# A change to a kernel

A Trainium2 kernel in raw Bass. Each change is traced through the code before it is run; then its result is given, and at the end why.

## The inputs

The reference program's inputs, by name, type and shape:

~~~text
L0_attn_x: float32 [2, 1024, 128]
L0_attn_w_qkv: float32 [384, 128]
L0_attn_w_out: float32 [128, 128]
L0_attn_b_out: float32 [128]
L0_ffn_Wg: float32 [128, 8]
L0_ffn_w1: float32 [128, 512]
L0_ffn_w2: float32 [512, 128]
L1_attn_in_proj_w: float32 [512, 128]
L1_attn_in_proj_b: float32 [512]
L1_attn_conv_w: float32 [256, 1, 4]
L1_attn_conv_b: float32 [256]
L1_attn_x_proj_w: float32 [40, 256]
L1_attn_dt_proj_w: float32 [256, 8]
L1_attn_dt_proj_b: float32 [256]
L1_attn_A_log: float32 [256, 16]
L1_attn_D_param: float32 [256]
L1_attn_out_proj_w: float32 [128, 256]
L1_attn_out_proj_b: float32 [128]
L1_ffn_w_up: float32 [512, 128]
L1_ffn_w_down: float32 [128, 512]
~~~

## The kernel

This version passes the check below. Parts that the changes do not touch are left out, as marked.

~~~python
from contextlib import ExitStack
import concourse.bass as bass
from concourse import mybir
F32 = mybir.dt.float32
BF16 = mybir.dt.bfloat16
ALU = mybir.AluOpType
ACT = mybir.ActivationFunctionType
AX = mybir.AxisListType
P = 128
CH = 512
TPC = CH // P
LN_EPS = 1e-5
# ... lines 13 to 19 stand in the diff
    T = B * L
    NT = T // P
    NC = T // CH
    TPB = L // P
    E = Wg.shape[1]
    DFF = w1.shape[1]
    KB = DFF // P
    H, HD, WIN = 16, 8, 64
    JG = 4
    HPG = H // JG
    DI = in_wT.shape[1] // 2
    HV = DI // P
    DC = conv_w.shape[1]
    NS = A_log.shape[1]
    RK = dt_wT.shape[0]
    KS3 = 3 * 2 * NS
    x_src = x_in.rearrange("b (t p) d -> p (b t) d", p=P)
    x_dst = out.rearrange("b (t p) d -> p (b t) d", p=P)
    with ExitStack() as ctx:
        def sb(name, shape, dt=F32):
            return ctx.enter_context(nc.sbuf_tensor(name, shape, dt))
        def sem(name):
            return ctx.enter_context(nc.semaphore(name))
# ... lines 43 to 49 left out
        wup = sb("wup", [P, DFF])
        wdn = sb("wdn", [P, KB, P])
# ... lines 52 to 57 left out
        alog = sb("alog", [P, HV * NS])
        aneg = sb("aneg", [P, HV * NS])
        dpar = sb("dpar", [P, HV])
        wop = sb("wop", [P, HV, P])
        bop = sb("bop", [1, TPC, P])
        ident = sb("ident", [P, P])
# ... lines 64 to 69 stand in the diff
        lneps = sb("lneps", [P, TPC])
        zeros = sb("zeros", [P, TPC])
# ... lines 72 to 81 left out
        xn, xT = xnT[:, 0:CH], xnT[:, CH:2 * CH]
# ... lines 83 to 85 left out
        def home(at, *dims):
            size = 1
            for d in dims:
                size *= d
            names = "abcd"[:len(dims)]
            flat = shared[:, at:at + size]
            if len(dims) == 1:
                return flat
            return flat.rearrange(f"p ({' '.join(names)}) -> p {' '.join(names)}", **dict(zip(names, dims)))
# ... lines 95 to 100 stand in the diff
        gz = sb("gz", [P, 8, TPC])
        g12 = sb("g12", [P, TPC, 2])
        gn = sb("gn", [P, TPC, 2])
        gs = sb("gs", [P, TPC])
        asum = sb("asum", [P, 2])
        thr = sb("thr", [P, 4])
# ... lines 107 to 112 left out
        xb = home(7680, 2, HV, DC - 1 + CH)
# ... lines 114 to 123 left out
        xw = spare[:, 2304:2304 + 2 * (64 + CH)].rearrange("p (c n) -> p c n", c=2)
# ... lines 125 to 132 left out
        c_dram = nc.dram_tensor("c_rows", [B, 2 * NS, L], F32, kind="Internal")
        bk01 = ctx.enter_context(nc.psum_tensor("bk01", [P, 1024], F32))
        bk2345 = ctx.enter_context(nc.psum_tensor("bk2345", [P, 2048], F32))
# ... lines 136 to 151 stand in the diff
        out_done = sem("out_done")
        def layer_norm_semaphores(name, ternary=False):
            return {
                "stats": sem(name + "_stats"),
                "ln_step": sem(name + "_lnstep"),
                "nscale": sem(name + "_nscale") if ternary else None,
                "veps": sem(name + "_veps"),
                "rstd": sem(name + "_rstd"),
                "xn": sem(name + "_xn"),
                "xpose": sem(name + "_xpose"),
            }
        class Ffn:
            def __init__(self, name, ternary, w_up, w_down, func):
                self.ternary, self.w_up, self.w_down, self.func = ternary, w_up, w_down, func
                self.ln = layer_norm_semaphores(name, ternary)
                self.xn, self.xpose = self.ln["xn"], self.ln["xpose"]
                self.xT = sem(name + "_xT")
                self.up = sem(name + "_up")
                self.h = sem(name + "_h")
                self.gstep = sem(name + "_gstep")
                self.down = sem(name + "_down")
# ... lines 173 to 178 stand in the diff
                else:
                    self.logit = sem(name + "_logit")
                    self.topd = sem(name + "_topd")
                    self.tope = sem(name + "_tope")
                    self.scale = sem(name + "_scale")
        moe0 = Ffn("moe0", False, w1s, w2s, ACT.Relu)
        moe1 = Ffn("moe1", False, w1s, w2s, ACT.Relu)
        ter0 = Ffn("ter0", True, wup, wdn, ACT.Gelu)
        ter1 = Ffn("ter1", True, wup, wdn, ACT.Gelu)
        at = {k: sem("at_" + k) for k in (
            "full", "free", "s", "max", "sub", "p", "pt", "pts", "pv", "rden", "cx", "cxt", "cxs", "op", "xupd")} | layer_norm_semaphores("at")
        m1 = {k: sem("m1_" + k) for k in (
            "xT", "proj", "xb", "cstep", "conv", "u", "g")} | layer_norm_semaphores("m1")
        m2 = {k: sem("m2_" + k) for k in (
            "xp", "xd", "bc", "hi", "rest", "mid", "s3", "c_out", "dt", "abs", "e", "w", "ln",
            "t", "s", "delta", "du", "B", "dBu", "dBup", "dA", "scan", "hC", "open", "sum", "y", "yg", "op", "xupd")}
        c_rep = [sem(f"c_rep{q}") for q in range(3)]
        b_rep = [sem(f"b_rep{q}") for q in range(2)]
        def xs(tok0, n):
            return x[:, bass.ds(tok0, n)]
# ... lines 199 to 202 left out
        def stepper(eng, s, base):
            count = [0]
            def link(ins):
                count[0] += 1
                ins.then_inc(s, 1)
                eng.wait_ge(s, base + count[0])
            return link
        LN_DVE = {False: 1, True: 4}
        def ln_stats(dve, r, idx, tok0, nt, ternary):
            link = stepper(dve, r["ln_step"], idx * LN_DVE[ternary])
            for i in range(nt):
                last = nc.vector.bn_stats(stats[:, i, :], xs(tok0 + i * D, D))
            link(last)
            carry_wait_vector()
            for i in range(nt):
                last = nc.vector.bn_aggr(mv[:, i, :], stats[:, i, :])
            last.then_inc(r["stats"], 1)
        def ln_apply(dve, r, idx, tok0, nt, ternary):
            dve.wait_ge(r["rstd"], idx + 1)
            scale = powers[:, 0:nt]
            if ternary:
                link = stepper(dve, r["ln_step"], idx * LN_DVE[ternary] + 1)
                link(nc.vector.tensor_tensor(rr[:, 0:nt], powers[:, TPC:TPC + nt], powers[:, 0:nt], ALU.mult))
                carry_wait_vector()
                nc.vector.tensor_scalar(rr[:, 0:nt], rr[:, 0:nt], RMS_EPS, None, ALU.add).then_inc(r["ln_step"], 1)
                dve.wait_ge(r["ln_step"], idx * LN_DVE[ternary] + 3)
                nc.vector.reciprocal(sd[:, 0:nt], rr[:, 0:nt]).then_inc(r["ln_step"], 1)
                dve.wait_ge(r["ln_step"], idx * LN_DVE[ternary] + 4)
                scale = nscale[:, 0:nt]
                nc.vector.tensor_tensor(scale, powers[:, 0:nt], sd[:, 0:nt], ALU.mult).then_inc(r["nscale"], 1)
                dve.wait_ge(r["nscale"], idx + 1)
            if not isinstance(idx, int) or idx > 0:
                dve.wait_ge(r["xpose"], idx)
            for i in range(nt):
                last = nc.vector.tensor_scalar(xn[:, i * D:(i + 1) * D], xs(tok0 + i * D, D), mv[:, i, 0:1],
                                               scale[:, i:i + 1], ALU.subtract, ALU.mult)
            last.then_inc(r["xn"], 1)
        def ln_pool(pool, r, idx, nt, ternary):
            pool.wait_ge(r["stats"], idx + 1)
            last = nc.gpsimd.tensor_tensor(veps[:, 0:nt], mv[:, 0:nt, 1], lneps[:, 0:nt], ALU.add)
            n = nt
            if ternary:
                last = nc.gpsimd.tensor_tensor(veps[:, TPC:2 * TPC], mv[:, :, 1], zeros[:, 0:TPC], ALU.add)
                n = 2 * TPC
# ... lines 247 to 257 stand in the diff
                link(last)
                nc.vector.tensor_tensor(topd[:, :, :], top[:, :, :], top[:, :, 0:1].to_broadcast([P, TPC, 8]),
                                        ALU.subtract).then_inc(f.topd, 1)
                dve.wait_ge(f.tope, c + 1)
# ... lines 262 to 269 left out
                link(nc.vector.tensor_tensor(gn[:, :, :], g12[:, :, :],
                                             gz[:, 4, :].rearrange("p (i o) -> p i o", o=1).to_broadcast([P, TPC, 2]),
                                             ALU.mult))
# ... lines 273 to 279 stand in the diff
                link(nc.vector.reciprocal(gs[:, :], gz[:, 2, :]))
            def update(c):
                dve.wait_ge(f.down, c + 1)
                if not f.ternary:
# ... lines 284 to 342 stand in the diff
                    last.then_inc(f.logit, 1)
                for k in range(KB):
# ... lines 345 to 407 stand in the diff
                    dve.wait_ge(at["s"], t + 1)
                nc.vector.tensor_reduce(smax[:, j * HPG:(j + 1) * HPG], s3d, AX.X, ALU.max).then_inc(at["max"], 1)
                dve.wait_ge(at["max"], t * JG + j + 1)
                m = smax[:, j * HPG:(j + 1) * HPG].rearrange("p (a o) -> p a o", o=1).to_broadcast([P, HPG, P])
                if t > 0:
                    dve.wait_ge(at["pt"], t * JG - JG + j + 1)
                nc.vector.tensor_tensor(ssub[:, j, :].rearrange("p (a k) -> p a k", a=HPG), s3d, m,
                                        ALU.subtract).then_inc(at["sub"], 1)
            def context(t):
                dve.wait_ge(at["pv"], t * JG + JG)
# ... lines 418 to 421 left out
                nc.vector.tensor_tensor(cx[:, :, :], psO[:, :, 0:HD],
                                        rden[:, :].rearrange("p (h o) -> p h o", o=1).to_broadcast([P, H, HD]),
                                        ALU.mult).then_inc(at["cx"], 1)
# ... lines 425 to 433 stand in the diff
                if t > 0:
                    context(t - 1)
                soften(t, 1)
                if t > 0:
                    update(t - 1)
# ... lines 439 to 457 stand in the diff
            def project_q(c):
                pe.wait_ge(at["free"], 5 * c + 1)
                nc.tensor.matmul(psQ, wqkv[:, 0:P], xw[:, c % 2, 64:64 + CH], start=True, stop=True
                                 ).then_inc(at["full"], 1)
            def project_k(c):
                pe.wait_ge(at["free"], 5 * c + 2)
                nc.tensor.matmul(psQ, wqkv[:, P:2 * P], xw[:, c % 2, 64:64 + CH], start=True, stop=True
                                 ).then_inc(at["full"], 1)
            def project_v(c, p):
                pe.wait_ge(at["free"], 5 * c + 3 + p)
                for n in range(4):
                    at_ = (4 * p + n) * 64
# ... lines 470 to 472 left out
            def mask_scores(t, j):
                if t > 0:
                    pe.wait_ge(at["sub"], t * JG - JG + j + 1)
                first = int(t % TPB == 0)
# ... lines 477 to 512 left out
            def context_t(t):
                pe.wait_ge(at["cx"], t + 1)
                nc.tensor.transpose(psX, cx[:, :, :].rearrange("p h e -> p (h e)"), ident[:, :]).then_inc(at["cxt"], 1)
            def project(t):
# ... lines 517 to 525 stand in the diff
            project_v(0, 0)
            project_v(0, 1)
            for t in range(NT):
# ... lines 529 to 549 left out
                if t + 1 < NT:
                    for j in range(JG):
                        mask_scores(t + 1, j)
                    scores(t + 1)
# ... lines 554 to 559 stand in the diff
            def take_x(c):
                if c % (NC // B) > 0:
                    act.wait_ge(at["free"], 5 * c - 4)
                    nc.scalar.copy(xw[:, c % 2, 0:64], xw[:, 1 - c % 2, CH:CH + 64])
                act.wait_ge(at["xpose"], c + 1)
                nc.scalar.copy(xw[:, c % 2, 64:64 + CH], psQ).then_inc(at["free"], 1)
# ... lines 566 to 580 left out
            def probs(t, j):
                act.wait_ge(at["sub"], t * JG + j + 1)
                nc.scalar.activation(ssub[:, j, :], ssub[:, j, :], ACT.Exp).then_inc(at["p"], 1)
            def probs_t(t, j):
                act.wait_ge(at["pt"], t * JG + j + 1)
                if t * JG + j >= 2:
                    act.wait_ge(at["pv"], t * JG + j - 1)
                nc.scalar.copy(pT[:, j % 2, :], psPT[j % 2]).then_inc(at["pts"], 1)
            def copy_ctx(t):
                act.wait_ge(at["cxt"], t + 1)
# ... lines 591 to 597 stand in the diff
            take_v(0, 1)
            for t in range(NT):
# ... lines 600 to 617 left out
                if ahead and i == 1:
# ... lines 619 to 637 stand in the diff
                        if k == 0:
                            last = nc.vector.tensor_scalar(cacc[:, h, :], src, cw[:, h, k:k + 1], cb[:, h:h + 1],
                                                           ALU.mult, ALU.add)
                        else:
                            last = nc.vector.scalar_tensor_tensor(out=cacc[:, h, :], in0=src, scalar=cw[:, h, k:k + 1],
                                                                  in1=cacc[:, h, :], op0=ALU.mult, op1=ALU.add)
# ... lines 644 to 680 stand in the diff
                    act.wait_ge(m1["proj"], c * PROJ + h + 1)
                    nc.scalar.activation(xb[:, r, h, DC - 1:], bank[h][:, :], ACT.Identity,
                                         bias=bin_[:, h:h + 1]).then_inc(m1["xb"], 1)
                act.wait_ge(m1["proj"], (c + 1) * PROJ)
                for h in range(HV):
                    i = nc.scalar.activation(g[:, h, bass.ds(c * CH, CH)], bank[HV + h][:, :], ACT.Silu,
# ... lines 687 to 704 stand in the diff
        dA = [bk45, bk67]
        ring = hst + hC + dBu
        POOL_EVERY = 4
        def ssm2_vector(dve):
            for i, (b, h) in enumerate(UNITS):
                e, w, ln, t = ring[4 * (i % 2)], ring[4 * (i % 2) + 1], ring[4 * (i % 2) + 2], ring[4 * (i % 2) + 3]
# ... lines 711 to 733 left out
            for k in range(STEPS):
# ... lines 735 to 743 left out
                nc.vector.tensor_tensor_scan(hst[k % 3][:, :], dA[k % 2][:, :], dBu[k % 3][:, :], 0.0,
                                             ALU.mult, ALU.add).then_inc(m2["scan"], 1)
            dve.wait_ge(m2["sum"], STEPS)
            last_b, last_h = UNITS[-1]
            nc.vector.tensor_tensor(g[:, last_h, last_b * L:(last_b + 1) * L], bk01[:, :],
                                    g[:, last_h, last_b * L:(last_b + 1) * L], ALU.mult).then_inc(m2["yg"], 1)
# ... lines 750 to 755 stand in the diff
                pool.wait_ge(m2["hi"], b + 1)
# ... lines 757 to 775 left out
            def gate(i):
                b, h = UNITS[i]
                pool.wait_ge(m2["y"], i + 1)
                nc.gpsimd.tensor_tensor(g[:, h, b * L:(b + 1) * L], ysb[:, :], g[:, h, b * L:(b + 1) * L], ALU.mult
                                        ).then_inc(m2["yg"], 1)
# ... lines 781 to 788 left out
            for k in range(STEPS):
# ... lines 790 to 798 left out
                if i > 0 and n == 5:
                    gate(i - 1)
# ... lines 801 to 807 stand in the diff
                        last = nc.tensor.matmul(dA[b][0:KS3 + RK, r * CH:(r + 1) * CH], wx[:, h, :],
                                                u[:, h, b * L + r * CH:b * L + (r + 1) * CH],
                                                start=(h == 0), stop=(h == HV - 1))
# ... lines 811 to 873 left out
        def ssm2_scalar(act):
            nc.scalar.preload_act_table_set("natural_log_exp_and_others")
            for b in range(B):
# ... lines 877 to 882 left out
                for h in range(HV):
                    i = b * HV + h
                    e, w, ln = ring[4 * (i % 2)], ring[4 * (i % 2) + 1], ring[4 * (i % 2) + 2]
# ... lines 886 to 899 left out
            for k in range(STEPS):
# ... lines 901 to 905 left out
                else:
                    act.wait_ge(m2["bc"], B)
                    act.wait_ge(m2["hi"], B)
                nc.scalar.activation(dA[k % 2][:, :], delta[:, i, :], ACT.Exp,
# ... lines 910 to 936 stand in the diff
        loads = [
            (wqkv[:, :], w_qkvT), (wo[:, :], w_outT), (bo[:, :], b_out.rearrange("(o n) -> o n", o=1)),
            (wup[:, :], upT), (wdn[:, :, :], downT.rearrange("(k p) n -> p k n", p=P)),
# ... lines 940 to 949 left out
        loads.append((wx[:, :, KS3:KS3 + RK], xpv[:, :, 0:RK]))
        block = ctx.enter_context(nc.Block())
        @block.sync
# ... lines 953 to 963 stand in the diff
            for q in range(STEPS // 4):
                i = q // 4
                b = UNITS[i][0]
                if i % HV == 0 and q % 4 == 0:
                    sp.wait_ge(m2["c_out"], 16 * B)
                if q >= 3:
                    sp.wait_ge(m2["hC"], 4 * (q - 3) + 4)
                group = c_dram[b, NS + q % 4 * 4:NS + q % 4 * 4 + 4, :].rearrange("(o n) l -> o n l", o=1)
                sp.dma_start(crep[:, q % 3 * 4:q % 3 * 4 + 4, :], group.to_broadcast([P, 4, L])).then_inc(c_rep[q % 3], 16)
                if i % HV == 0 and q % 2 == 0 and q % 4 < 4:
                    half_ = q % 4 // 2
                    if b > 0:
                        sp.wait_ge(m2["dBup"], (i - 1) * 4 + 2 * half_ + 2)
# ... lines 977 to 983 stand in the diff
        @block.gpsimd
        def _(pool):
            link = stepper(pool, set_pool_step, 0)
# ... lines 987 to 993 left out
            link(nc.gpsimd.memset(zeros[:, :], 0.0))
# ... lines 995 to 1001 stand in the diff
            for j in range(JG):
# ... lines 1003 to 1010 left out
            link(nc.gpsimd.memset(mask1[0:64, 1, 0:64], MASKED))
# ... lines 1012 to 1020 stand in the diff
                select(sel[:, :, :], ALU.not_equal, 1.0, -2 * NS * r, [[-1, NS], [0, P]], 1)
# ... lines 1022 to 1076 stand in the diff
    from concourse import mybir as _mybir
    from concourse.bass_utils import run_bass_kernel_spmd as _run
# ... lines 1079 to 1084 left out
    conv = plain("L1_attn_conv_w")
# ... lines 1086 to 1104 left out
~~~

## The check

Each version is built for the chip and then run in the instruction-level simulator with its race detector on. The run must end, and the outputs must be finite and agree with the reference within bounds. A version can fail by a data race, a semaphore race, a deadlock, NaN or inf, wrong values, a read of memory that it has not written, or a refusal by the build. The simulator fills memory that was never written with NaN and refuses most reads of bytes that still belong to an earlier tile. The race detector takes semaphore waits and drains, with what follows from them, as order. Queue order serves between TensorE's matmuls and transposes, except in the row-tile case below; on another engine it does not order a compute instruction's write after an earlier compute instruction's read, whatever the distance. It also counts as data races, when nothing orders them, two engines on one PSUM bank and 32-partition quadrant, reads included; two matmuls from different row tiles of one tiling mode into one bank and quadrant; and two Pool instructions in which different Q7 cores both read or both write the same 16 partitions, the cores being counted from each operand's start partition. A wait on an engine's compute instruction covers its earlier compute instructions. Most reads of SBUF or PSUM bytes last written under another tensor's name are refused, padding included.

## Change 1, to the kernel above

~~~diff
--- before.py
+++ after.py
@@ -13,7 +13,6 @@
 RMS_EPS = 1e-8
 F32_EPS = 1.1920928955078125e-07
 MASKED = -1.0e30
-FREE = 2
 def macaron_kernel(nc, x_in, w_qkvT, w_outT, b_out, Wg, w1, w2, in_wT, in_b, conv_w, conv_b,
                    xp_wT, dt_wT, dt_b, A_log, D_param, op_wT, op_b, upT, downT, out):
     B, L, D = x_in.shape
@@ -64,6 +63,7 @@
         identb = sb("identb", [P, P], BF16)
         ones = sb("ones", [P, P])
         qmask = sb("qmask", [P, HPG])
+        quarter = sb("quarter", [P, 1])
         sel = sb("sel", [KS3, NS, P], BF16)
         diagD = sb("diagD", [P, HV, P])
         half = sb("half", [P, H])
@@ -95,6 +95,7 @@
         hT = home(0, KB, CH)
         hsq = home(2048, KB, CH)
         aw = home(4096, DFF)
+        ssum = home(7104, CH)
         top = sb("top", [P, TPC, 8])
         topd = sb("topd", [P, TPC, 8])
         tope = sb("tope", [P, TPC, 8])
@@ -136,16 +137,17 @@
         bk23, bk45 = bk2345[:, 0:1024], bk2345[:, 1024:2048]
         bank = [bk01[:, 0:512], bk01[:, 512:1024], bk23[:, 0:512], bk23[:, 512:1024]]
         bk67 = ctx.enter_context(nc.psum_tensor("bk67", [P, 1024], F32))
-        psT, psD = bk45[:, 0:512], bk45[:, 512:1024]
+        psT, bank5 = bk45[:, 0:512], bk45[:, 512:1024]
         psG, psQ = bk67[:, 0:512], bk67[:, 512:1024]
+        psD = [psQ, bank5]
         w_in = sem("w_in")
-        x_inp = sem("x_inp")
+        x_inp = [sem(f"x_inp{c}") for c in range(NC)]
         w_moe = sem("w_moe")
         set_pool = sem("set_pool")
         set_attn = sem("set_attn")
         set_ssm = sem("set_ssm")
+        set_front = sem("set_front")
         set_pool_step = sem("set_pool_step")
-        set_pe = sem("set_pe")
         set_act = sem("set_act")
         set_dve = sem("set_dve")
         set_dve_step = sem("set_dve_step")
@@ -173,6 +175,8 @@
                 self.xupd = sem(name + "_xupd")
                 if ternary:
                     self.hsq = sem(name + "_hsq")
+                    self.sq = sem(name + "_sq")
+                    self.ssum = sem(name + "_ssum")
                     self.ssq = sem(name + "_ssq")
                     self.gsum = sem(name + "_gsum")
                     self.rms = sem(name + "_rms")
@@ -247,11 +251,43 @@
             last.then_inc(r["veps"], 1)
             pool.wait_ge(r["veps"], idx + 1)
             nc.gpsimd.tensor_tensor(powers[:, 0:n], veps[:, 0:n], lnpow[:, 0:n], ALU.pow).then_inc(r["rstd"], 1)
-        def ffn_vector(dve, f, before, count):
-            dve.wait_ge(before, count)
+        class Norm:
+            def __init__(self, r, ternary, ready, before):
+                self.r, self.ternary, self.ready, self.before = r, ternary, ready, before
+            def first(self, dve, c):
+                dve.wait_ge(*self.ready(c))
+                ln_stats(dve, self.r, c, c * CH, TPC, self.ternary)
+            def second(self, dve, c):
+                if c == 0 and self.before:
+                    dve.wait_ge(*self.before)
+                ln_apply(dve, self.r, c, c * CH, TPC, self.ternary)
+            def root(self, pool, c):
+                ln_pool(pool, self.r, c, TPC, self.ternary)
+        n_moe0 = Norm(moe0.ln, False, lambda c: (x_inp[c], 16), None)
+        n_at = Norm(at, False, lambda c: (moe0.xupd, c + 1), (moe0.xpose, NC))
+        n_moe1 = Norm(moe1.ln, False, lambda c: (at["xupd"], TPC * (c + 1)), (at["xpose"], NC))
+        n_ter0 = Norm(ter0.ln, True, lambda c: (moe1.xupd, c + 1), (moe1.xpose, NC))
+        n_m1 = Norm(m1, False, lambda c: (ter0.xupd, c + 1), (ter0.xpose, NC))
+        n_ter1 = Norm(ter1.ln, True, lambda c: (m2["xupd"], c * CH // L + 1), (m1["xpose"], NC))
+        def lead(dve, n):
+            n.first(dve, 0)
+            n.second(dve, 0)
+            n.first(dve, 1)
+        def advance(dve, n, following, c):
+            if c + 1 < NC:
+                n.second(dve, c + 1)
+            elif following:
+                following.second(dve, 0)
+            if c + 2 < NC:
+                n.first(dve, c + 2)
+            elif following:
+                following.first(dve, c + 2 - NC)
+        def ffn_vector(dve, f, n, following):
             def gate(c):
                 link = stepper(dve, f.gstep, c * 8)
                 dve.wait_ge(f.logit, c + 1)
+                if f is moe0 and c == 2:
+                    thresholds(dve)
                 carry_wait_vector()
                 for i in range(TPC):
                     last = nc.vector.max(top[:, i, :], psG[:, i * 8:(i + 1) * 8])
@@ -273,7 +309,7 @@
                 nc.vector.tensor_tensor(gs[:, :], gn[:, :, 0], gn[:, :, 1], ALU.add).then_inc(f.scale, 1)
             def rms(c):
                 link = stepper(dve, f.gstep, c * 2)
-                dve.wait_ge(f.ssq, c + 1 + FREE)
+                dve.wait_ge(f.ssq, c + 1)
                 nc.vector.tensor_scalar(gz[:, 0, :], psG[:, 0:TPC], 1.0 / DFF, None, ALU.mult).then_inc(f.gsum, 1)
                 dve.wait_ge(f.rms, c + 1)
                 link(nc.vector.tensor_scalar(gz[:, 2, :], gz[:, 1, :], RMS_EPS, 2.0, ALU.add, ALU.mult))
@@ -284,59 +320,50 @@
                     dve.wait_ge(f.scale, c + 1)
                 for i in range(TPC):
                     at_ = c * CH + i * D
-                    last = nc.vector.scalar_tensor_tensor(out=xs(at_, D), in0=psD[:, i * D:(i + 1) * D],
+                    last = nc.vector.scalar_tensor_tensor(out=xs(at_, D), in0=psD[c % 2][:, i * D:(i + 1) * D],
                                                           scalar=gs[:, i:i + 1], in1=xs(at_, D),
                                                           op0=ALU.mult, op1=ALU.add)
                 last.then_inc(f.xupd, 1)
-            side = rms if f.ternary else gate
-            t_ = f.ternary
-            ln_stats(dve, f.ln, 0, 0, TPC, t_)
-            ln_apply(dve, f.ln, 0, 0, TPC, t_)
-            ln_stats(dve, f.ln, 1, CH, TPC, t_)
-            with dve.Fori(0, NC - 2) as c:
-                ln_apply(dve, f.ln, c + 1, c * CH + CH, TPC, t_)
-                ln_stats(dve, f.ln, c + 2, c * CH + 2 * CH, TPC, t_)
-                side(c)
+            for c in range(NC):
+                advance(dve, n, following, c)
+                if f.ternary:
+                    rms(c)
+                else:
+                    gate(c)
                 update(c)
-            ln_apply(dve, f.ln, NC - 1, (NC - 1) * CH, TPC, t_)
-            for c in range(NC - 2, NC):
-                side(c)
-                update(c)
-        def ffn_pool(pool, f):
-            def squares(c):
-                for k in range(KB):
-                    pool.wait_ge(f.h, c * KB + k + 1)
-                    if not isinstance(c, int) or c > 0:
-                        pool.wait_ge(f.ssq, c + FREE)
-                    nc.gpsimd.tensor_tensor(hsq[:, k, :], hT[:, k, :], hT[:, k, :], ALU.mult).then_inc(f.hsq, 1)
-            def root(c):
-                pool.wait_ge(f.gsum, c + 1)
-                nc.gpsimd.tensor_tensor(gz[:, 1, :], gz[:, 0, :], half[:, 0:TPC], ALU.pow).then_inc(f.rms, 1)
-            ln_pool(pool, f.ln, 0, TPC, f.ternary)
-            ln_pool(pool, f.ln, 1, TPC, f.ternary)
-            with pool.Fori(0, NC - 2) as c:
-                if f.ternary:
-                    squares(c)
-                ln_pool(pool, f.ln, c + 2, TPC, f.ternary)
-                if f.ternary:
-                    root(c)
-            if f.ternary:
-                for c in range(NC - 2, NC):
-                    squares(c)
-                    root(c)
-        def transposes(pe, xn_s, xpose_s, xT_s, idx):
-            pe.wait_ge(xn_s, idx + 1)
-            if not isinstance(idx, int) or idx > 0:
+                if f is moe0 and c == 0:
+                    magnitudes(dve)
+                if f is moe0 and c >= 2:
+                    ternary_weights(dve, c - 2)
+        def ffn_pool(pool, f, c):
+            for k in range(KB):
+                pool.wait_ge(f.h, c * KB + k + 1)
+                if c > 0:
+                    pool.wait_ge(f.sq, c)
+                nc.gpsimd.tensor_tensor(hsq[:, k, :], hT[:, k, :], hT[:, k, :], ALU.mult).then_inc(f.hsq, 1)
+        def ffn_root(pool, f, c):
+            pool.wait_ge(f.gsum, c + 1)
+            nc.gpsimd.tensor_tensor(gz[:, 1, :], gz[:, 0, :], half[:, 0:TPC], ALU.pow).then_inc(f.rms, 1)
+        def transposes(pe, r, xT_s, idx, before=None):
+            pe.wait_ge(r["xn"], idx + 1)
+            if idx > 0:
                 pe.wait_ge(xT_s, idx)
+            elif before:
+                pe.wait_ge(*before)
             for i in range(TPC):
                 last = nc.tensor.transpose(psT[:, i * P:(i + 1) * P], xn[:, i * P:(i + 1) * P], ident[:, :])
-            last.then_inc(xpose_s, 1)
-        def ffn_tensor(pe, f):
+            last.then_inc(r["xpose"], 1)
+        def ffn_tensor(pe, f, following, psG_free, psD_free):
             def up(c):
                 pe.wait_ge(f.xT, c + 1)
                 if not f.ternary:
-                    if not isinstance(c, int) or c > 0:
-                        pe.wait_ge(f.topd, c + FREE)
+                    if c > 0:
+                        pe.wait_ge(f.topd, c)
+                    elif psG_free:
+                        pe.wait_ge(*psG_free)
+                    if f is moe0 and c == 2:
+                        pe.wait_ge(set_dve_step, 1)
+                        nc.tensor.matmul(psG[:, 64:66], ones[:, :], asum[:, :], start=True, stop=True)
                     for i in range(TPC):
                         last = nc.tensor.matmul(psG[:, i * 8:(i + 1) * 8], xT[:, i * P:(i + 1) * P], wg[:, :],
                                                 start=True, stop=True)
@@ -345,63 +372,74 @@
                     nc.tensor.matmul(bank[k][:, :], f.w_up[:, k * P:(k + 1) * P], xT[:, :],
                                      start=True, stop=True).then_inc(f.up, 1)
             def down(c):
-                if not isinstance(c, int) or c > 0:
-                    pe.wait_ge(f.xupd, c + FREE)
+                if c > 1:
+                    pe.wait_ge(f.xupd, c - 1)
+                elif psD_free:
+                    pe.wait_ge(*psD_free(c))
                 for k in range(KB):
                     pe.wait_ge(f.h, c * KB + k + 1)
                     for i in range(TPC):
-                        last = nc.tensor.matmul(psD[:, i * P:(i + 1) * P], hT[:, k, i * P:(i + 1) * P],
+                        last = nc.tensor.matmul(psD[c % 2][:, i * P:(i + 1) * P], hT[:, k, i * P:(i + 1) * P],
                                                 f.w_down[:, k, :], start=(k == 0 and i == 0), stop=(k == KB - 1),
                                                 skip_group_check=True)
                 last.then_inc(f.down, 1)
+            def column_sums(c):
+                if c > 0:
+                    pe.wait_ge(f.gsum, c)
+                elif psG_free:
+                    pe.wait_ge(*psG_free)
+                for k in range(KB):
+                    pe.wait_ge(f.hsq, c * KB + k + 1)
+                    last = nc.tensor.matmul(psG[32 * k:32 * k + 32, :], ones[:, 0:32], hsq[:, k, :],
+                                            start=True, stop=True)
+                last.then_inc(f.sq, 1)
+            def token_sums(c):
+                pe.wait_ge(f.ssum, c + 1)
+                for i in range(TPC):
+                    last = nc.tensor.matmul(psG[:, i:i + 1], ssum[:, i * P:(i + 1) * P], quarter[:, 0:1],
+                                            start=True, stop=True)
+                last.then_inc(f.ssq, 1)
+            for c in range(NC):
+                up(c)
+                if f.ternary and c > 0:
+                    token_sums(c - 1)
+                if c + 1 < NC:
+                    transposes(pe, f.ln, f.xT, c + 1)
+                elif following:
+                    following(pe)
+                down(c)
                 if f.ternary:
-                    for k in range(KB):
-                        pe.wait_ge(f.hsq, c * KB + k + 1)
-                        for i in range(TPC):
-                            last = nc.tensor.matmul(psG[:, i:i + 1], hsq[:, k, i * P:(i + 1) * P], ones[:, 0:1],
-                                                    start=(k == 0 and i == 0), stop=(k == KB - 1),
-                                                    skip_group_check=True)
-                    last.then_inc(f.ssq, 1)
-            transposes(pe, f.xn, f.xpose, f.xT, 0)
-            with pe.Fori(0, NC - 1) as c:
-                up(c)
-                transposes(pe, f.xn, f.xpose, f.xT, c + 1)
-                down(c)
-            up(NC - 1)
-            down(NC - 1)
-        def copy_xT(act, xpose_s, xT_s, used_s, used, idx):
-            act.wait_ge(xpose_s, idx + 1)
-            if not isinstance(idx, int) or idx > 0:
-                act.wait_ge(used_s, used)
+                    column_sums(c)
+            if f.ternary:
+                token_sums(NC - 1)
+        def copy_xT(act, r, xT_s, idx, used):
+            act.wait_ge(r["xpose"], idx + 1)
+            if used:
+                act.wait_ge(*used)
             nc.scalar.copy(xT[:, :], psT).then_inc(xT_s, 1)
-        def ffn_scalar(act, f):
-            def hidden(c):
+        def ffn_scalar(act, f, following):
+            if f.ternary:
+                nc.scalar.preload_act_table(f.func)
+            for c in range(NC):
                 for k in range(KB):
                     act.wait_ge(f.up, c * KB + k + 1)
                     nc.scalar.activation(hT[:, k, :], bank[k][:, :], f.func).then_inc(f.h, 1)
-            def gate(c):
-                act.wait_ge(f.topd, c + 1 + FREE)
-                nc.scalar.activation(tope[:, :, :], topd[:, :, :], ACT.Exp).then_inc(f.tope, 1)
-            if f.ternary:
-                nc.scalar.preload_act_table(f.func)
-            copy_xT(act, f.xpose, f.xT, f.up, 0, 0)
-            with act.Fori(0, NC - 1) as c:
-                hidden(c)
-                copy_xT(act, f.xpose, f.xT, f.up, (c + 1) * KB, c + 1)
-                if not f.ternary:
-                    gate(c)
-            hidden(NC - 1)
-            if not f.ternary:
-                gate(NC - 1)
+                if c + 1 < NC:
+                    copy_xT(act, f.ln, f.xT, c + 1, (f.up, (c + 1) * KB))
+                elif following:
+                    following(act)
+                if f.ternary:
+                    act.wait_ge(f.sq, c + 1)
+                    if c > 0:
+                        act.wait_ge(f.ssq, c)
+                    nc.scalar.copy(ssum[:, :], psG).then_inc(f.ssum, 1)
+                else:
+                    act.wait_ge(f.topd, c + 1)
+                    nc.scalar.activation(tope[:, :, :], topd[:, :, :], ACT.Exp).then_inc(f.tope, 1)
         psO = bk67[:, 0:H * (HD + 1)].rearrange("p (h e) -> p h e", e=HD + 1)
         psP, psX = bk67[:, 160:160 + P], bk67[:, 288:288 + P]
-        psPT = [psT, psD]
+        psPT = [psT, bank5]
         def attn_vector(dve):
-            dve.wait_ge(moe0.xupd, NC + FREE)
-            def ln_first(c):
-                ln_stats(dve, at, c, c * CH, TPC, False)
-            def ln_second(c):
-                ln_apply(dve, at, c, c * CH, TPC, False)
             def soften(t, j):
                 s3d = bank[j][:, :].rearrange("p (a k) -> p a k", a=HPG)
                 if j == 0:
@@ -425,9 +463,6 @@
             def update(t):
                 dve.wait_ge(at["op"], t + 1)
                 nc.vector.tensor_tensor(xs(t * D, D), psP, xs(t * D, D), ALU.add).then_inc(at["xupd"], 1)
-            ln_first(0)
-            ln_second(0)
-            ln_first(1)
             for t in range(NT):
                 c, i = t // TPC, t % TPC
                 soften(t, 0)
@@ -439,19 +474,33 @@
                 soften(t, 2)
                 soften(t, 3)
                 if i == 0 and c + 1 < NC:
-                    ln_second(c + 1)
+                    n_at.second(dve, c + 1)
                 if i == TPC - 1 and c + 2 < NC:
-                    ln_first(c + 2)
+                    n_at.first(dve, c + 2)
+                if t == 2:
+                    scan_weights(dve)
+                if t == NT - 3:
+                    n_moe1.first(dve, 0)
+                if t == NT - 2:
+                    n_moe1.second(dve, 0)
+                if t == NT - 1:
+                    n_moe1.first(dve, 1)
             context(NT - 1)
             update(NT - 1)
-        def attn_pool(pool):
-            with pool.Fori(0, NC) as c:
-                ln_pool(pool, at, c, TPC, False)
+        def transpose_first(pe):
+            pe.wait_ge(at["xn"], 1)
+            pe.wait_ge(moe0.xT, NC)
+            for i in range(TPC):
+                last = nc.tensor.transpose(psT[:, i * P:(i + 1) * P], xn[:, i * P:(i + 1) * P], ident[:, :])
+            last.then_inc(at["xpose"], 1)
+        def take_first(act):
+            act.wait_ge(set_attn, 1)
+            act.wait_ge(at["xpose"], 1)
+            nc.scalar.copy(xw[:, 0, 64:64 + CH], psT).then_inc(at["free"], 1)
         def attn_tensor(pe):
             def transpose_x(c):
                 pe.wait_ge(at["xn"], c + 1)
-                if c > 0:
-                    pe.wait_ge(at["free"], 5 * c)
+                pe.wait_ge(at["free"], 5 * c)
                 for i in range(TPC):
                     last = nc.tensor.transpose(psQ[:, i * P:(i + 1) * P], xn[:, i * P:(i + 1) * P], ident[:, :])
                 last.then_inc(at["xpose"], 1)
@@ -517,9 +566,11 @@
                 pe.wait_ge(at["cxs"], t + 1)
                 nc.tensor.matmul(psP, cxT[:, :], wo[:, :], start=True, stop=False)
                 nc.tensor.matmul(psP, ones[0:1, :], bo[0:1, :], start=False, stop=True).then_inc(at["op"], 1)
-            transpose_x(0)
+            pe.wait_ge(w_in, 16 * len(loads))
+            pe.wait_ge(moe0.xupd, NC - 1)
             project_q(0)
             project_k(0)
+            pe.wait_ge(set_attn, 1)
             for j in range(JG):
                 mask_scores(0, j)
             scores(0)
@@ -554,6 +605,8 @@
                 prob_t(t, 3)
                 values(t, 2)
                 values(t, 3)
+                if t == NT - 1:
+                    transposes(pe, moe1.ln, moe1.xT, 0, (at["pts"], NT * JG - 1))
             context_t(NT - 1)
             project(NT - 1)
         def attn_scalar(act):
@@ -591,7 +644,6 @@
                 if t > 0:
                     act.wait_ge(at["op"], t)
                 nc.scalar.copy(cxT[:, :], psX).then_inc(at["cxs"], 1)
-            take_x(0)
             take_q(0)
             take_k(0)
             take_v(0, 0)
@@ -619,19 +671,19 @@
                     take_q(c + 1)
                 if ahead and i == 2:
                     take_v(c + 1, 0)
+                if t == 0:
+                    act.wait_ge(w_in, 16 * len(loads))
+                    nc.scalar.activation(aneg[:, :], alog[:, :], ACT.Exp).then_inc(set_act, 1)
+            copy_xT(act, moe1.ln, moe1.xT, 0, (moe0.up, NC * KB))
             copy_ctx(NT - 1)
         CPB = L // CH
         PROJ = 2 * HV
         def ssm1_vector(dve):
-            dve.wait_ge(ter0.xupd, NC + FREE)
-            def ln(c):
-                ln_stats(dve, m1, c, c * CH, TPC, False)
-                ln_apply(dve, m1, c, c * CH, TPC, False)
             def conv(c, r):
                 link = stepper(dve, m1["cstep"], c * (DC - 1))
-                dve.wait_ge(m1["xb"], (c + 1) * HV + FREE)
-                if not isinstance(c, int) or c > 0:
-                    dve.wait_ge(m1["u"], c + FREE)
+                dve.wait_ge(m1["xb"], (c + 1) * HV)
+                if c > 0:
+                    dve.wait_ge(m1["u"], c)
                 for k in range(DC):
                     for h in range(HV):
                         src = xb[:, r, h, k:k + CH]
@@ -644,37 +696,26 @@
                     if k < DC - 1:
                         link(last)
                 last.then_inc(m1["conv"], 1)
-            ln(0)
-            with dve.Fori(0, B - 1) as b:
-                for r in range(CPB):
-                    ln(b * CPB + r + 1)
-                    conv(b * CPB + r, r)
-            c0 = (B - 1) * CPB
-            for r in range(CPB):
-                if r < CPB - 1:
-                    ln(c0 + r + 1)
-                conv(c0 + r, r)
-        def ssm1_pool(pool):
-            with pool.Fori(0, NC) as c:
-                ln_pool(pool, m1, c, TPC, False)
+            for c in range(NC):
+                advance(dve, n_m1, None, c)
+                conv(c, c % CPB)
         def ssm1_tensor(pe):
             def proj(c):
                 pe.wait_ge(m1["xT"], c + 1)
-                if not isinstance(c, int) or c > 0:
-                    pe.wait_ge(m1["xb"], c * HV + FREE)
-                    pe.wait_ge(m1["g"], c + FREE)
+                if c > 0:
+                    pe.wait_ge(m1["xb"], c * HV)
+                    pe.wait_ge(m1["g"], c)
                 for k in range(PROJ):
                     nc.tensor.matmul(bank[k][:, :], win[:, k * P:(k + 1) * P], xT[:, :],
                                      start=True, stop=True).then_inc(m1["proj"], 1)
-            transposes(pe, m1["xn"], m1["xpose"], m1["xT"], 0)
-            with pe.Fori(0, NC - 1) as c:
+            for c in range(NC):
                 proj(c)
-                transposes(pe, m1["xn"], m1["xpose"], m1["xT"], c + 1)
-            proj(NC - 1)
+                if c + 1 < NC:
+                    transposes(pe, m1, m1["xT"], c + 1)
         def ssm1_scalar(act):
             def chunk(c, r, last):
                 if r > 0:
-                    act.wait_ge(m1["xb"], c * HV + FREE)
+                    act.wait_ge(m1["xb"], c * HV)
                     for h in range(HV):
                         i = nc.scalar.copy(xb[:, r, h, 0:DC - 1], xb[:, r - 1, h, CH:CH + DC - 1])
                 for h in range(HV):
@@ -687,18 +728,14 @@
                                              bias=bin_[:, HV + h:HV + h + 1])
                 i.then_inc(m1["g"], 1)
                 if not last:
-                    copy_xT(act, m1["xpose"], m1["xT"], m1["proj"], (c + 1) * PROJ, c + 1)
+                    copy_xT(act, m1, m1["xT"], c + 1, (m1["proj"], (c + 1) * PROJ))
                 act.wait_ge(m1["conv"], c + 1)
                 for h in range(HV):
                     i = nc.scalar.activation(u[:, h, bass.ds(c * CH, CH)], cacc[:, h, :], ACT.Silu)
                 i.then_inc(m1["u"], 1)
             nc.scalar.preload_act_table(ACT.Silu)
-            copy_xT(act, m1["xpose"], m1["xT"], m1["proj"], 0, 0)
-            with act.Fori(0, B - 1) as b:
-                for r in range(CPB):
-                    chunk(b * CPB + r, r, False)
-            for r in range(CPB):
-                chunk((B - 1) * CPB + r, r, r == CPB - 1)
+            for c in range(NC):
+                chunk(c, c % CPB, c == NC - 1)
         UNITS = [(b, h) for b in range(B) for h in range(HV)]
         STEPS = len(UNITS) * NS
         z_of = [bk01, bk23]
@@ -750,6 +787,8 @@
             for b in range(B):
                 dve.wait_ge(m2["op"], b + 1)
                 nc.vector.tensor_tensor(xs(b * L, L), dA[b][:, :], xs(b * L, L), ALU.add).then_inc(m2["xupd"], 1)
+                if b == 0:
+                    lead(dve, n_ter1)
         def ssm2_pool(pool):
             for b in range(B):
                 pool.wait_ge(m2["bc"], b + 1)
@@ -801,7 +840,7 @@
                 if 0 < i < len(UNITS) - 1 and n == 8:
                     delta_u(i + 1)
         def ssm2_tensor(pe):
-            pe.wait_ge(m1["u"], NC + FREE)
+            pe.wait_ge(m1["u"], NC)
             for b in range(B):
                 for r in range(CPB):
                     for h in range(HV):
@@ -910,27 +949,28 @@
                                      scale=aneg[:, h * NS + n:h * NS + n + 1]).then_inc(m2["dA"], 1)
                 if i > 0 and n == 4:
                     take_sum(i - 1)
-        def weights_vector(dve):
+        def magnitudes(dve):
             dve.wait_ge(w_in, 16 * len(loads))
             link = stepper(dve, set_dve_step, 0)
             nc.vector.tensor_reduce(asum[:, 0:1], wup[:, :], AX.X, ALU.add, apply_absolute_value=True)
             link(nc.vector.tensor_reduce(asum[:, 1:2], wdn[:, :, :], AX.XY, ALU.add, apply_absolute_value=True))
+        def thresholds(dve):
+            link = stepper(dve, set_dve_step, 1)
+            nc.vector.tensor_scalar(thr[:, 0:2], psG[:, 64:66], 0.5 / (DFF * D), None, ALU.mult)
+            link(nc.vector.tensor_scalar(thr[:, 2:4], psG[:, 64:66], -0.5 / (DFF * D), None, ALU.mult))
+        def ternary_weights(dve, i):
+            link = stepper(dve, set_dve_step, 2 + 3 * i)
+            w = (wup[:, :], wdn[:, :, :].rearrange("p k n -> p (k n)"))[i]
+            link(nc.vector.tensor_scalar(aw[:, :], w, thr[:, i:i + 1], None, ALU.is_gt))
+            link(nc.vector.scalar_tensor_tensor(out=w, in0=w, scalar=thr[:, 2 + i:3 + i], in1=aw[:, :],
+                                                op0=ALU.is_lt, op1=ALU.subtract))
+            link(nc.vector.tensor_scalar(w, w, -1.0, None, ALU.mult))
+        def scan_weights(dve):
             dve.wait_ge(set_act, 1)
             nc.vector.tensor_scalar(aneg[:, :], aneg[:, :], -1.0, None, ALU.mult)
             for h in range(HV):
-                nc.vector.tensor_scalar(diagD[:, h, :], ident[:, :], dpar[:, h:h + 1], None, ALU.mult)
-            dve.wait_ge(set_pe, 1)
-            nc.vector.tensor_scalar(thr[:, 0:2], psG[:, 0:2], 0.5 / (DFF * D), None, ALU.mult)
-            link(nc.vector.tensor_scalar(thr[:, 2:4], psG[:, 0:2], -0.5 / (DFF * D), None, ALU.mult))
-            for i, w in enumerate((wup[:, :], wdn[:, :, :].rearrange("p k n -> p (k n)"))):
-                link(nc.vector.tensor_scalar(aw[:, :], w, thr[:, i:i + 1], None, ALU.is_gt))
-                link(nc.vector.scalar_tensor_tensor(out=w, in0=w, scalar=thr[:, 2 + i:3 + i], in1=aw[:, :],
-                                                    op0=ALU.is_lt, op1=ALU.subtract))
-                last = nc.vector.tensor_scalar(w, w, -1.0, None, ALU.mult)
+                last = nc.vector.tensor_scalar(diagD[:, h, :], ident[:, :], dpar[:, h:h + 1], None, ALU.mult)
             last.then_inc(set_dve, 1)
-        credited = [m1["xb"], m1["u"], m1["g"]]
-        for f in (moe0, moe1, ter0, ter1):
-            credited += [f.xupd, f.ssq if f.ternary else f.topd]
         first_loads = [
             (wg[:, :], Wg), (w1s[:, :], w1), (w2s[:, :, :], w2.rearrange("(k p) n -> p k n", p=P)),
         ]
@@ -953,11 +993,9 @@
         def _(sp):
             for c in range(NC):
                 sp.dma_start(x[:, c * CH:(c + 1) * CH].rearrange("p (t d) -> p t d", d=D),
-                             x_src[:, c * TPC:(c + 1) * TPC, :]).then_inc(x_inp, 16)
+                             x_src[:, c * TPC:(c + 1) * TPC, :]).then_inc(x_inp[c], 16)
             for dst, src in loads:
                 sp.dma_start(dst, src).then_inc(w_in, 16)
-            for s in credited:
-                sp.sem_inc(s, FREE)
             for b in range(B):
                 sp.wait_ge(m2["bc"], b + 1)
                 sp.dma_start(c_dram[b], bc[b][0:2 * NS, :]).then_inc(m2["c_out"], 16)
@@ -977,7 +1015,7 @@
                     group = c_dram[b, 0:NS, :].rearrange("(o n e) l -> o n e l", o=1, e=4)[:, 2 * half_:2 * half_ + 2, 3, :]
                     sp.dma_start(brep[:, 2 * half_:2 * half_ + 2, :], group.to_broadcast([P, 2, L])).then_inc(b_rep[half_], 16)
             for c in range(NC):
-                sp.wait_ge(ter1.xupd, c + 1 + FREE)
+                sp.wait_ge(ter1.xupd, c + 1)
                 sp.dma_start(x_dst[:, c * TPC:(c + 1) * TPC, :],
                              x[:, c * CH:(c + 1) * CH].rearrange("p (t d) -> p t d", d=D)).then_inc(out_done, 16)
             sp.wait_ge(out_done, 16 * NC)
@@ -995,7 +1033,8 @@
             link(nc.gpsimd.memset(ident[:, :], 0.0))
             select(ident[:, :], ALU.not_equal, 1.0, 0, [[-1, P]], 1)
             nc.gpsimd.memset(ones[:, :], 1.0).then_inc(set_pool, 1)
-            ffn_pool(pool, moe0)
+            for c in range(NC):
+                n_moe0.root(pool, c)
             link(nc.gpsimd.memset(identb[:, :], 0.0))
             select(identb[:, :], ALU.not_equal, 1.0, 0, [[-1, P]], 1)
             link(nc.gpsimd.memset(qmask[:, :], HD ** -0.5))
@@ -1012,9 +1051,11 @@
             link(nc.gpsimd.memset(xw[:, :, 0:64], 0.0))
             link(nc.gpsimd.memset(kT[:, :, 0:64], 0.0))
             nc.gpsimd.memset(va[:, :, :, :, :], 1.0).then_inc(set_attn, 1)
-            attn_pool(pool)
-            pool.wait_ge(at["xupd"], NT)
-            link(nc.gpsimd.memset(xb[:, :, :, :], 0.0))
+            for c in range(2):
+                n_at.root(pool, c)
+            link(nc.gpsimd.memset(quarter[:, :], 0.0))
+            for k in range(KB):
+                link(nc.gpsimd.memset(quarter[32 * k:32 * k + 1, :], 1.0))
             link(nc.gpsimd.memset(xd[:, :], 1.0))
             link(nc.gpsimd.memset(sel[:, :, :], 0.0))
             for r in range(2):
@@ -1022,55 +1063,74 @@
             nc.gpsimd.affine_select(out=sel[:, :, :], in_=sel[:, :, :], compare_op=ALU.not_equal, fill=1.0,
                                     base=-4 * NS, pattern=[[-1, NS], [0, P]],
                                     channel_multiplier=1).then_inc(set_ssm, 1)
-            ffn_pool(pool, moe1)
-            ffn_pool(pool, ter0)
-            ssm1_pool(pool)
+            for c in range(2, NC):
+                n_at.root(pool, c)
+            for c in range(NC):
+                n_moe1.root(pool, c)
+            nc.gpsimd.memset(xb[:, 0, :, 0:DC - 1], 0.0).then_inc(set_front, 1)
+            for c in range(2):
+                n_ter0.root(pool, c)
+            for c in range(NC):
+                ffn_pool(pool, ter0, c)
+                if c + 2 < NC:
+                    n_ter0.root(pool, c + 2)
+                else:
+                    n_m1.root(pool, c + 2 - NC)
+                ffn_root(pool, ter0, c)
+            for c in range(2, NC):
+                n_m1.root(pool, c)
             ssm2_pool(pool)
-            ffn_pool(pool, ter1)
+            for c in range(2):
+                n_ter1.root(pool, c)
+            for c in range(NC):
+                ffn_pool(pool, ter1, c)
+                if c + 2 < NC:
+                    n_ter1.root(pool, c + 2)
+                ffn_root(pool, ter1, c)
         @block.scalar
         def _(act):
             for dst, src in first_loads:
                 act.dma_start(dst, src).then_inc(w_moe, 16)
             act.preload_act_table(ACT.Exp)
-            ffn_scalar(act, moe0)
-            act.wait_ge(w_in, 16 * len(loads))
-            nc.scalar.activation(aneg[:, :], alog[:, :], ACT.Exp).then_inc(set_act, 1)
-            act.wait_ge(set_attn, 1)
+            copy_xT(act, moe0.ln, moe0.xT, 0, None)
+            ffn_scalar(act, moe0, take_first)
             attn_scalar(act)
-            ffn_scalar(act, moe1)
-            ffn_scalar(act, ter0)
+            ffn_scalar(act, moe1, lambda act: copy_xT(act, ter0.ln, ter0.xT, 0, (moe1.up, NC * KB)))
+            ffn_scalar(act, ter0, lambda act: copy_xT(act, m1, m1["xT"], 0, (ter0.up, NC * KB)))
             act.wait_ge(set_ssm, 1)
+            act.wait_ge(set_front, 1)
             ssm1_scalar(act)
             ssm2_scalar(act)
-            ffn_scalar(act, ter1)
+            copy_xT(act, ter1.ln, ter1.xT, 0, (m1["proj"], NC * PROJ))
+            ffn_scalar(act, ter1, None)
         @block.vector
         def _(dve):
             dve.wait_ge(set_pool, 1)
-            ffn_vector(dve, moe0, x_inp, 16 * NC)
-            weights_vector(dve)
+            lead(dve, n_moe0)
+            ffn_vector(dve, moe0, n_moe0, n_at)
             attn_vector(dve)
-            ffn_vector(dve, moe1, at["xupd"], NT)
-            ffn_vector(dve, ter0, moe1.xupd, NC + FREE)
+            ffn_vector(dve, moe1, n_moe1, n_ter0)
+            ffn_vector(dve, ter0, n_ter0, n_m1)
             ssm1_vector(dve)
             ssm2_vector(dve)
-            ffn_vector(dve, ter1, m2["xupd"], B)
+            ffn_vector(dve, ter1, n_ter1, None)
         @block.tensor
         def _(pe):
             pe.wait_ge(w_moe, 16 * len(first_loads))
             pe.wait_ge(set_pool, 1)
-            ffn_tensor(pe, moe0)
-            pe.wait_ge(set_dve_step, 1)
-            nc.tensor.matmul(psG[:, 0:2], ones[:, :], asum[:, :], start=True, stop=True).then_inc(set_pe, 1)
-            pe.wait_ge(set_dve, 1)
-            pe.wait_ge(w_in, 16 * len(loads))
-            pe.wait_ge(set_attn, 1)
+            transposes(pe, moe0.ln, moe0.xT, 0)
+            ffn_tensor(pe, moe0, transpose_first, None, None)
             attn_tensor(pe)
-            ffn_tensor(pe, moe1)
-            ffn_tensor(pe, ter0)
+            ffn_tensor(pe, moe1, lambda pe: transposes(pe, ter0.ln, ter0.xT, 0, (moe1.xT, NC)), (at["xupd"], NT), None)
+            pe.wait_ge(set_dve_step, 8)
+            ffn_tensor(pe, ter0, lambda pe: transposes(pe, m1, m1["xT"], 0, (ter0.xT, NC)), (moe1.topd, NC),
+                       lambda c: (moe1.xupd, c + 3))
             pe.wait_ge(set_ssm, 1)
             ssm1_tensor(pe)
+            pe.wait_ge(set_dve, 1)
             ssm2_tensor(pe)
-            ffn_tensor(pe, ter1)
+            transposes(pe, ter1.ln, ter1.xT, 0)
+            ffn_tensor(pe, ter1, None, (m2["xupd"], B), lambda c: (m2["xupd"], B))
 def kernel(**inputs):
     import numpy as _np
     import concourse.bacc as _bacc
~~~

### Trace

1. Hunks in order.
- `FREE` goes. `quarter` [P,1] is added, with `ssum = home(7104, CH)` (floats 7104..7615 of `shared`).
- `psD` becomes [psQ (bank 7), bank5].
- Semaphores: `x_inp` is one per chunk; `set_front`, `sq` and `ssum` are new; `set_pe` goes.
- `Norm`, `lead` and `advance` carry layer norm across phases.
- The FFN loops are unrolled. The ternary sum of squares becomes `column_sums`, an ACT copy and `token_sums`, all on psG (bank 6).
- Attention: the first transpose goes through psT, moe1's norm starts inside the loop, and `aneg` moves in.
- ssm1 is unrolled, and ter1's norm leads inside ssm2.
- Weight preparation is split into `magnitudes`, `thresholds`, `ternary_weights` and `scan_weights`.
- Pool: `xb` zeroing is narrowed, and `xd` and `sel` move earlier. The engine bodies are rewired.

2. Sizes. `xs(b * L, L)` is added to 1024-column `dA[b]`, and `L0_attn_x` is [2, 1024, 128], so L=1024, B=2, NC=4, NT=16, CPB=2. Four banks serve KB=4. `ternary_weights(dve, c - 2)` then gets i=0,1 only. `ssum` ends at 7616, below `xb` at 7680. The semaphores printed sum to about 153.

3. Norm buffers. Can `mv` or `powers` be overwritten while read? The order is first(0), second(0), first(1), then second(c+1), first(c+2). In `ln_stats`, `link(last)` waits on the DVE's own increment, covering the earlier `ln_apply` reads before `bn_aggr` writes `mv`. Pool writes `veps` and `powers` only after that `stats`. The transition in moe0 is c=2: moe0.second(3), at.first(0); c=3: at.second(0), at.first(1). Same order, so it closes. Ternary `ln_step`: first(0) 1, second(0) 2,3,4, first(1) waits 5 = 4+1. Consistent.

4. `xn` reuse. Each second(0) after moe0's waits `before`: `(moe0.xpose, NC)` for attention, and alike for the others. Does this block moe0 at c=3? PE does transposes(3) in its trip c=2 after up(2); up(2) needs `topd` 2 and `set_dve_step` 1, both set by DVE before its trip 2 ends. No cycle.

5. moe0 end. ACT c=3: hidden, `take_first` (waits `set_attn` and `at["xpose"]` 1), then `topd` 4. PE c=3: up(3), `transpose_first` waiting `at["xn"]` 1 and `moe0.xT` 4. DVE c=3 runs `advance` before gate(3). Pool signals `set_attn` before `n_at.root(0)`, with no printed wait on DVE beyond moe0's stats. It runs. `take_first` brings `free` to 1, as project_q(0) needs; transpose_x(1) waits 5.

6. psD. down(2) waits `xupd` 1, down(3) waits 2: the last reader of each bank. project_q(0) writes psQ after `pe.wait_ge(moe0.xupd, NC - 1)`, that is 3, covering update(2). update(3) may still read bank5. Its next writer is prob_t for odd j, which must follow probabilities made from DVE's soften, issued after update(3); prob_t's own lines are left out. moe1: down follows up(0), which waited `at["xupd"]` 16; that rests on ACT's last `copy_ctx`, behind its reads of psQ and bank5. ter0: down(0) waits moe1.xupd 3 and down(1) waits 4, the right banks. ter1 waits `m2["xupd"]` 2.

7. Thresholds. At c=2 PE waits `set_dve_step` 1 and writes psG[:, 64:66], then logits with `start=True`. Are columns 64:66 lost? The Trainium skill's PSUM page says first_mm clears bits, not data, so they stay. DVE reads them after `logit` 3; up(3) waits `topd` 3, a later DVE increment. Steps: 1, 2, then 3..5 and 6..8; PE waits 8 before ter0. Each in-place weight step is linked. Closed.

8. Ternary sums. `column_sums` writes ones[:,0:32]ᵀ·hsq[k] to partitions 32k..32k+31, 512 columns, one bank. Contraction is over 128 partitions, so there is no row tile, and column offsets 0/32/64/96 are legal. All 128 partitions are written before ACT copies psG. `quarter` is 1 at partitions 0,32,64,96 and 0 elsewhere, so token_sums gives the sum over k once. Its memsets are linked and precede Pool's `hsq` increments, which PE waits on.

9. psG handovers. ACT copies after `sq` c+1; PE overwrites after `ssum` c+1; DVE reads after `ssq` c+1; PE's next column_sums waits `gsum` c. ACT rewrites `ssum` after `ssq` c. For c=0, ter0 waits `(moe1.topd, NC)`, after every max on psG. Closed.

10. hT and hsq. ACT hidden(c+1) waits `up`, queued on PE after column_sums(c), which waited every `hsq` of chunk c; so Pool's and PE's reads are done. Pool rewrites hsq after `sq` c. Closed.

11. ter0 liveness. rms(0) needs token_sums(0), after up(1), needing xn 2; DVE's advance(0) comes first. Pool trip 0: squares, root(2), ffn_root(0). DVE second(2) in trip 1 finds rstd 3. Trip 2: n_m1.first(0) waits ter0.xupd 1. Trip 3: second(0) waits ter0.xpose 4 and m1 rstd 1, given by Pool in trip 2. PE trip 3: up(3), token_sums(2), m1's transposes, down(3), column_sums(3), token_sums(3). No cycle.

12. Attention end. t=13 first(0), t=14 second(0), t=15 first(1) need at.xupd 4, at.xpose 4 and xupd 8, all earlier. PE's moe1 transposes write psT after `pts` 63, the copy of t=15, j=2, the last even j. ACT copies xT before copy_ctx(15); PE transposes before context_t(15). It runs. scan_weights at t=2 waits `set_act`, given by ACT at t=0.

13. ssm1. Only xb slot 0 columns 0..DC-2 need zeros: chunks 0 and 2 use r=0, chunks 1 and 3 copy from r-1. The memset follows all moe1 stats, hence at.xupd 16; ACT waits `set_front`. Columns from DC-1 are written by ACT first. conv(c) waits xb 2(c+1) and `u` c; `cacc` and psums are handed over without credits.

14. ssm2 to ter1. `lead` sits between b=0 and b=1. second(0) waits rstd from Pool, after `ssm2_pool`, whose work precedes op. PE's transposes write psT in bank 4 after ter1.xn 1, later than DVE's read of dA[0]; DVE's b=1 read uses banks 6 and 7. DVE waited `m2["sum"]` STEPS, so the scan buffers are spent. rms at ter1 c=3 has no advance before it, yet the wait on `rms` follows `gsum`, covering update(2)'s read of `gs` before its rewrite.

15. Removed orders. PE no longer waits `set_dve` before attention, so `ternary_weights(1)` writes `aw` (4096..4607) while take_q may already write. Also `memset(xd)` now runs before `at["xupd"]` NT. Do these share bytes with attention buffers? The placements of qm, kT and xd are left out. `xb`, visibly a `home` view, is kept late. No printed line shows an overlap, so neither is a finding, but both remain risks.

16. Weighing. No printed access is unordered and no wait lacks its increment. The riskiest visible one is psG between PE, ACT and DVE, closed by `pe.wait_ge(f.gsum, c)` and the other waits of step 9. The remaining doubt is a race on `aw` or `xd` in unseen placements. The forecast is a pass.

Verdict before the run: it passes the check (chance of passing: 76 in 100).

### Result

The version passed the check. It also gave the right result on a Trainium2 chip.

## Why change 1 passed

A near version failed with a data race:

~~~text
PsumBankConflict: PSUM bank conflict (core 0): DVE READ(bk67) and the earlier PE WRITE(bk67) both use PSUM bank 6, partitions 0-31, and nothing orders them: the earlier instruction is PE instruction #1569 and engine DVE is only synchronized with PE instructions through #1565.
Prior Instruction I-5448 :  PE Matmult out=[dt.float32@bk67_set+24:[[1024, 128], [1, 8]]] in=[dt.float32@wg_set:[[8, 128], [1, 8]], dt.float32@xnT_set+896:[[1024, 128], [1, 128]]] start_tensor_calc=True stop_tensor_calc=True tile_size=(128, 128) tile_position=(0, 0)  update:S[moe1_logit]++1
[cut]
~~~

From that version to this one:

~~~diff
--- before.py
+++ after.py
@@ -360,4 +360,6 @@
                     if c > 0:
                         pe.wait_ge(f.topd, c)
+                    elif psG_free:
+                        pe.wait_ge(*psG_free)
                     if f is moe0 and c == 2:
                         pe.wait_ge(set_dve_step, 1)
@@ -1120,5 +1122,5 @@
             ffn_tensor(pe, moe0, transpose_first, None, None)
             attn_tensor(pe)
-            ffn_tensor(pe, moe1, lambda pe: transposes(pe, ter0.ln, ter0.xT, 0, (moe1.xT, NC)), None, None)
+            ffn_tensor(pe, moe1, lambda pe: transposes(pe, ter0.ln, ter0.xT, 0, (moe1.xT, NC)), (at["xupd"], NT), None)
             pe.wait_ge(set_dve_step, 8)
             ffn_tensor(pe, ter0, lambda pe: transposes(pe, m1, m1["xT"], 0, (ter0.xT, NC)), (moe1.topd, NC),
~~~

In attention, bank 6 (`psG`, the first half of `bk67`) also holds `psO`, `psP` and `psX`. The last reader is DVE's `update(NT - 1)`, which reads `psP` after `at["op"]` 16. PE gives that increment on the second matmul of `project(NT - 1)` and then enters moe1's `up(0)`, whose four gate matmuls write `psG`. At c=0 the `topd` wait does not apply, and `moe1.xT` does not wait for that DVE read. `pe.wait_ge(*psG_free)` with `(at["xupd"], NT)` holds PE until update 16 has completed. The same wait covers the last `context`.

The near version lacked the `elif psG_free:` branch and passed `None` for moe1. Its message names the write: `wg_set`, `bk67_set+24` with 8 columns, `update:S[moe1_logit]++1`, the gate matmul for i=3. DVE was synchronized through PE #1565 and the write is #1569, four matmuls later, which matches four gate matmuls after `project`'s last. The DVE instruction is not named; likely it is the last `update`, reading `psP`.

The deciding rule is the check's: two engines may not use one PSUM bank and 32-partition quadrant unordered, even at different columns. The Trainium skill's PSUM page reports the same collision on trn2.

The trace in hindsight. The forecast was right, but the deciding risk was only half closed. Step 6 found that moe1's `up(0)` "waited `at["xupd"]` 16", and used it for psQ and bank5. Neither it nor step 9, which lists the psG handovers, says that bank 6 holds `psP` and `psO`, read by DVE at the end of attention. Step 16 ranked another psG handover as riskiest.

The 153 semaphores, `pts` 63 and the `set_dve_step` counts recount correctly.

Step 6 on prob_t and copy_ctx, and step 15 on `aw` and `xd`, rested on left-out lines. The pass settles these doubts for the simulator; the separate chip run gave the right result.

To carry over. When phases of an unrolled kernel are joined and one PSUM bank has different names in each, list every name on that bank and check that the next phase's first write waits for the previous phase's last reader on another engine, since a `c > 0` wait leaves the first trip unguarded.
